# Window-shift copies moved from the ACT and SP queues into the GpSimd bias loop, with one completion semaphore per window slot

A Trainium2 kernel in raw Bass, reviewed for correctness before it was run.

## The reference

~~~python
import numpy as np
import jax
import jax.numpy as jnp
def _softmax(x, axis=-1):
    return jax.nn.softmax(x, axis=axis)
def _gelu(x):
    return jax.nn.gelu(x, approximate=True)
def _silu(x):
    return jax.nn.silu(x)
def _sigmoid(x):
    return jax.nn.sigmoid(x)
def _layernorm(x, axis=-1, eps=1e-05):
    m = jnp.mean(x, axis=axis, keepdims=True)
    v = jnp.var(x, axis=axis, keepdims=True)
    return (x - m) / jnp.sqrt(v + eps)
def _scatter_add(tgt, idx, src, axis=0):
    return tgt.at[idx].add(src)
def _segment_sum(src, seg, n):
    return jax.ops.segment_sum(src, seg, n)
kernel_name = 'mk_adaln_ffn_d1_seqx_r8_70fc4b'
def setup_inputs(seed: int=0):
    np.random.seed(seed)
    _w = jnp.asarray
    def _rec_inputs():
        import jax
        import jax.numpy as jnp
        _rk = jax.random.key(seed)
        x = -0.000125 + 0.9999 * jax.random.normal(jax.random.fold_in(_rk, 1), (64, 32, 512), jnp.float32)
        _lenS = 32 - jax.random.randint(jax.random.fold_in(_rk, 7), (64,), 0, max(1, 32 // 4) + 1, jnp.int32)
        _lenS2 = 32 - jax.random.randint(jax.random.fold_in(_rk, 8), (64,), 0, max(1, 32 // 4) + 1, jnp.int32)
        cond_128 = 0.0061147 + 1.02565 * jax.random.normal(jax.random.fold_in(_rk, 11), (64, 128), jnp.float32)
        fside_S_0 = -0.022604 + 0.987366 * jax.random.normal(jax.random.fold_in(_rk, 12), (32,), jnp.float32)
        return (x, cond_128, fside_S_0)
    x, cond_128, fside_S_0 = _rec_inputs()
    def _L0_cond_setup():
        import jax, jax.numpy as jnp
        import numpy as np
        from jax import lax
        N, C_IN, L = (32, 32, 512)
        C_OUT, K, GROUPS = (32, 9, 4)
        C_DIM, PAD, STRIDE = (128, 4, 1)
        key = jax.random.key(seed)
        k1, k2, k3, k4, k5 = jax.random.split(key, 5)
        x = jax.random.normal(k1, (N, C_IN, L), dtype=jnp.float32)
        c = jax.random.normal(k2, (N, C_DIM), dtype=jnp.float32)
        weight = jax.random.normal(k3, (C_OUT, C_IN // GROUPS, K), dtype=jnp.float32)
        c_weight = jax.random.normal(k4, (C_OUT, C_DIM), dtype=jnp.float32)
        bias = jax.random.normal(k5, (C_OUT,), dtype=jnp.float32)
        return {'x': x, 'c': c, 'weight': weight, 'c_weight': c_weight, 'bias': bias}
    _L0_cond_all = _L0_cond_setup()
    _L0_cond_in = {k: v for k, v in _L0_cond_all.items() if k in ('weight', 'c_weight')}
    del _L0_cond_all
    def _L0_ffn_setup():
        import jax, jax.numpy as jnp
        import numpy as np
        BATCH, TOK, DIM, OUT = (4, 256, 512, 512)
        E, R, TOP_K = (8, 16, 2)
        SCALING = 16.0 / R
        key = jax.random.key(seed)
        ks = jax.random.split(key, 6)
        return {'x': jax.random.normal(ks[0], (BATCH, TOK, DIM), dtype=jnp.float32), 'W_base': jax.random.normal(ks[1], (OUT, DIM), dtype=jnp.float32) / np.sqrt(DIM), 'b_base': jax.random.normal(ks[2], (OUT,), dtype=jnp.float32) * 0.01, 'W_gate': jax.random.normal(ks[3], (E, DIM), dtype=jnp.float32) * 0.01, 'A': jax.random.normal(ks[4], (E, R, DIM), dtype=jnp.float32) / np.sqrt(DIM), 'B': jax.random.normal(ks[5], (OUT, OUT // OUT * R * 0 + R), dtype=jnp.float32)[None].repeat(E, 0) * 0.0 + jax.random.normal(ks[5], (E, OUT, R), dtype=jnp.float32) * 0.02}
    _L0_ffn_all = _L0_ffn_setup()
    _L0_ffn_in = {k: v for k, v in _L0_ffn_all.items() if k in ('W_base', 'b_base', 'W_gate', 'A', 'B')}
    del _L0_ffn_all
    return {'x': x, 'cond_128': cond_128, 'fside_S_0': fside_S_0, 'L0_cond_weight': _L0_cond_in['weight'], 'L0_cond_c_weight': _L0_cond_in['c_weight'], 'L0_ffn_W_base': _L0_ffn_in['W_base'], 'L0_ffn_b_base': _L0_ffn_in['b_base'], 'L0_ffn_W_gate': _L0_ffn_in['W_gate'], 'L0_ffn_A': _L0_ffn_in['A'], 'L0_ffn_B': _L0_ffn_in['B']}
def reference(x, cond_128, fside_S_0, L0_cond_weight, L0_cond_c_weight, L0_ffn_W_base, L0_ffn_b_base, L0_ffn_W_gate, L0_ffn_A, L0_ffn_B):
    import jax
    import jax.numpy as jnp
    def _L0_cond_ref(x, c, weight, c_weight, bias):
        import jax, jax.numpy as jnp
        import numpy as np
        from jax import lax
        N, C_IN, L = (32, 32, 512)
        C_OUT, K, GROUPS = (32, 9, 4)
        C_DIM, PAD, STRIDE = (128, 4, 1)
        out = lax.conv_general_dilated(x, weight, window_strides=(STRIDE,), padding=[(PAD, PAD)], dimension_numbers=('NCH', 'OIH', 'NCH'), feature_group_count=GROUPS)
        ctx = jnp.einsum('nd,od->no', c, c_weight)
        out = out + ctx[:, :, None] + bias[None, :, None]
        return out
    def _L0_ffn_ref(x, W_base, b_base, W_gate, A, B):
        import jax, jax.numpy as jnp
        import numpy as np
        BATCH, TOK, DIM, OUT = (4, 256, 512, 512)
        E, R, TOP_K = (8, 16, 2)
        SCALING = 16.0 / R
        result = jnp.einsum('bnd,od->bno', x, W_base) + b_base
        logits = jnp.einsum('bnd,ed->bne', x, W_gate)
        probs = jax.nn.softmax(logits.astype(jnp.float32), axis=-1)
        top_p, top_i = jax.lax.top_k(probs, TOP_K)
        top_p = top_p / jnp.sum(top_p, axis=-1, keepdims=True)
        top_p = top_p.astype(x.dtype)
        route_w = jnp.sum(jax.nn.one_hot(top_i, E, dtype=x.dtype) * top_p[..., None], axis=-2)
        h = jnp.einsum('bnd,erd->bner', x, A)
        hw = h * route_w[..., None]
        delta = jnp.einsum('bner,eor->bno', hw, B)
        return result + delta * SCALING
    x = x + _L0_ffn_ref(_L0_cond_ref(x, cond_128, L0_cond_weight, L0_cond_c_weight, fside_S_0), L0_ffn_W_base, L0_ffn_b_base, L0_ffn_W_gate, L0_ffn_A, L0_ffn_B)
    return x
_drawn_inputs = setup_inputs
def setup_inputs(seed=0):
    import zlib
    import numpy as np
    out = dict(_drawn_inputs(seed))
    spreads = {}
    factors = {'L0_ffn_b_base': 64.0}
    for name, (base, spread) in spreads.items():
        noise = np.random.default_rng([zlib.crc32(name.encode()), seed]).standard_normal(out[name].shape)
        drawn = base * np.exp(spread * noise) if base else spread * noise
        out[name] = jnp.asarray(drawn.astype(out[name].dtype))
    for name, factor in factors.items():
        out[name] = (out[name] * factor).astype(out[name].dtype)
    return out
~~~

## The kernel before

This version passed the check below.

~~~python
from contextlib import ExitStack
import concourse.bass as bass
from concourse import mybir
ALU = mybir.AluOpType
ACT = mybir.ActivationFunctionType
AX = mybir.AxisListType
F32 = mybir.dt.float32
F32R = mybir.dt.float32r
P = 128
class Tile:
    def __init__(self, j, round=0, unroll=4):
        self.j, self.round, self.unroll = j, round, unroll
        self.k = unroll * round + j
        self.parity, self.slot = j % 2, j % 4
        self.before = unroll // 2 * round + j // 2
    def after(self, n):
        return Tile(self.j + n, self.round, self.unroll)
    def exists(self, tiles):
        return not isinstance(self.k, int) or 0 <= self.k < tiles
def for_tiles(eng, step, tiles, loop_first, rounds, unroll):
    for k in range(loop_first):
        step(Tile(k))
    with eng.Fori(0, rounds) as round:
        for j in range(unroll):
            step(Tile(loop_first + j, round, unroll))
    for k in range(loop_first + rounds * unroll, tiles):
        step(Tile(k))
def wait(eng, semaphore, value):
    if not isinstance(value, int) or value > 0:
        eng.wait_ge(semaphore, value)
def build(nc, x, cond, bias, conv_w, ctx_w, w_base, b_base, w_gate, lora_a, lora_b, out):
    N, CH, L = x.shape
    _, CG, TAPS = conv_w.shape
    G = CH // CG
    COND = cond.shape[1]
    OUT = w_base.shape[0]
    E, R, _ = lora_a.shape
    ER = E * R
    PH = 4
    Q = L // PH
    T = P // CH
    TG = T * G
    TILES = N // T
    BLK = (PH + TAPS - 1) // PH
    ROWS = PH * CG
    QP = Q + 2
    OB = OUT // P
    PADW = PH * BLK + PH
    NOBODY = -3.0e38
    TAKEN = 3.0e38
    STORE_LAG = 5
    SHIFT_LEAD = 2
    assert (Q, T, BLK, ROWS, E, ER, COND, OUT) == (P, 4, 3, 32, 8, P, P, 4 * P) and TILES % 2 == 0
    x_rows = x.rearrange("n c l -> (n c) l").rearrange("(k tg c) l -> k c tg l", tg=TG, c=CG)
    out_rows = out.rearrange("n c l -> (n c) l").rearrange("(k tg c) l -> k c tg l", tg=TG, c=CG)
    with ExitStack() as ctx:
        def sb(name, shape, dtype=F32):
            return ctx.enter_context(nc.sbuf_tensor(name, shape, dtype))
        def sem(name):
            return ctx.enter_context(nc.semaphore(name))
        def pair(name):
            return [sem(f"{name}_even"), sem(f"{name}_odd")]
        x_sb = sb("x_sb", [P, TILES, L])
        x_ph = [sb(f"x_ph{r}", [P, PH, Q]) for r in range(2)]
        win = [sb(f"win{r}", [P, TG * QP]) for r in range(4)]
        conv_sb = [sb(f"conv_sb{r}", [P, T, Q]) for r in range(2)]
        c_T = [sb(f"c_T{r}", [P, PH, P]) for r in range(2)]
        c_hi = [sb(f"c_hi{r}", [P, PH, P], F32R) for r in range(2)]
        c_lo = [sb(f"c_lo{r}", [P, PH, P], F32R) for r in range(2)]
        hw = [sb(f"hw{r}", [P, ER]) for r in range(2)]
        hw_hi = [sb(f"hw_hi{r}", [P, P], F32R) for r in range(2)]
        hw_lo = [sb(f"hw_lo{r}", [P, P], F32R) for r in range(2)]
        out_sb = [sb(f"out_sb{r}", [P, OUT]) for r in range(2)]
        neg_max = sb("neg_max", [P, 1])
        expo = sb("expo", [P, E])
        total = sb("total", [P, 1])
        inv_total = sb("inv_total", [P, 1])
        logits = sb("logits", [P, 2 * E])
        ranked = sb("ranked", [P, E])
        top2 = sb("top2", [P, E])
        rest = sb("rest", [P, 2 * E])
        is_chosen = sb("is_chosen", [P, E])
        chosen = sb("chosen", [P, E])
        chosen_sum = sb("chosen_sum", [P, 1])
        inv_chosen = sb("inv_chosen", [P, 1])
        ident = sb("ident", [P, P])
        ones = sb("ones", [1, N])
        b_bc = sb("b_bc", [P, OUT])
        w_nat = sb("w_nat", [P, OB, L])
        a_nat = sb("a_nat", [P, L])
        gate_nat = sb("gate_nat", [E, L])
        b_nat = sb("b_nat", [P, E, OB, R])
        b_ob = sb("b_ob", [P, OB, E, R])
        cond_nat = sb("cond_nat", [N, COND])
        ctxw_nat = sb("ctxw_nat", [CH, COND])
        bias_rep = sb("bias_rep", [1, G, PH, CG])
        taps_nat = sb("taps_nat", [CH, CG, TAPS])
        taps_pad = sb("taps_pad", [CH, CG, PADW])
        taps_win = sb("taps_win", [CH, BLK, PH, PH, CG])
        taps_T = sb("taps_T", [ROWS, BLK, PH, CH])
        conv_lhs = sb("conv_lhs", [P, G, PH, CG])
        w_hi = sb("w_hi", [P, PH, OUT], F32R)
        w_lo = sb("w_lo", [P, PH, OUT], F32R)
        ag_T = sb("ag_T", [P, PH, ER + E])
        b_hi = sb("b_hi", [P, OUT], F32R)
        b_lo = sb("b_lo", [P, OUT], F32R)
        cond_T = sb("cond_T", [COND, N])
        ctxw_rep = sb("ctxw_rep", [COND, G, PH, CG])
        ctx_T = sb("ctx_T", [P, N])
        bank = [ctx.enter_context(nc.psum_tensor(f"bank{i}", [P, 512], F32)) for i in range(8)]
        conv_ps, trans_ps, low_ps, y_ps = bank[0:2], bank[2:4], bank[4:6], bank[6:8]
        W_BANKS, B_BANK = (5, 6, 7, 5), 6
        H = slice(0, ER)
        LOGITS = slice(ER, ER + E)
        HW_T = slice(2 * P, 3 * P)
        x_loaded, shuffled, windowed, stored = pair("x_loaded"), pair("shuffled"), pair("windowed"), pair("stored")
        w_loaded, a_loaded, gate_loaded, b_loaded = sem("w_loaded"), sem("a_loaded"), sem("gate_loaded"), sem("b_loaded")
        b_ordered = sem("b_ordered")
        ctx_loaded, taps_loaded, bb_loaded = sem("ctx_loaded"), sem("taps_loaded"), sem("bb_loaded")
        ident_step, pads_zero, preset = sem("ident_step"), sem("pads_zero"), sem("preset")
        taps_step, tap_order = sem("taps_step"), sem("tap_order")
        prep_done, prep_kept = sem("prep_done"), sem("prep_kept")
        prep_lo = sem("prep_lo")
        by_phase, conv_done, conv_kept = sem("by_phase"), sem("conv_done"), sem("conv_kept")
        trans_done, c_T_ready = sem("trans_done"), sem("c_T_ready")
        c_hi_ready, c_lo_ready = sem("c_hi_ready"), sem("c_lo_ready")
        low_done, exp_done, route_step, hw_ready = sem("low_done"), sem("exp_done"), sem("route_step"), sem("hw_ready")
        hw_trans_done, hw_hi_ready, hw_lo_ready = sem("hw_trans_done"), sem("hw_hi_ready"), sem("hw_lo_ready")
        y_done, out_ready, biased = sem("y_done"), sem("out_ready"), sem("biased")
        ROUTE_STEPS = 9
        block = ctx.enter_context(nc.Block())
        def shift_window(eng, t):
            eng.wait_ge(shuffled[t.parity], 16 * PH * (t.before + 1))
            w, done = win[t.slot], windowed[t.parity]
            eng.dma_start(w[0:ROWS, 1:], w[ROWS:2 * ROWS, :-1]).then_inc(done, 16)
            eng.dma_start(w[2 * ROWS:3 * ROWS, :-1], w[ROWS:2 * ROWS, 1:]).then_inc(done, 16)
        @block.sync
        def _(sp):
            def load_x(t):
                sp.dma_start(x_sb[:, t.k, :], x_rows[t.k]).then_inc(x_loaded[t.parity], 16)
            def shuffle(t):
                wait(sp, conv_done, t.k - 3)
                for b in range(PH):
                    rows = win[t.slot][ROWS + b * CG:ROWS + (b + 1) * CG, :].rearrange("c (tg j) -> c tg j", j=QP)
                    sp.dma_start(rows[:, :, 1:1 + Q], x_ph[t.parity][:, b, :]).then_inc(shuffled[t.parity], 16)
            def store(t):
                sp.wait_ge(out_ready, t.k + 1)
                sp.dma_start(out_rows[t.k], out_sb[t.parity][:, :]).then_inc(stored[t.parity], 16)
            def step(t):
                sp.wait_ge(by_phase, t.k + 1)
                if t.after(2).exists(TILES):
                    load_x(t.after(2))
                if t.after(-STORE_LAG).exists(TILES):
                    store(t.after(-STORE_LAG))
                shuffle(t)
                if isinstance(t.k, int) and 1 <= t.k <= SHIFT_LEAD:
                    shift_window(sp, t.after(-1))
            load_x(Tile(0))
            load_x(Tile(1))
            sp.wait_ge(pads_zero, 1)
            for_tiles(sp, step, TILES, loop_first=STORE_LAG + 1, rounds=2, unroll=4)
            for k in range(TILES - STORE_LAG, TILES):
                store(Tile(k))
            for r in range(2):
                sp.wait_ge(stored[r], 16 * TILES // 2)
        @block.gpsimd
        def _(pool):
            pool.dma_start(cond_nat[:, :], cond).then_inc(ctx_loaded, 16)
            pool.dma_start(ctxw_nat[:, :], ctx_w).then_inc(ctx_loaded, 16)
            bias_src = bias.rearrange("(a g s o) -> a g s o", a=1, g=G, s=1).to_broadcast([1, G, PH, CG])
            pool.dma_start(bias_rep[:, :, :, :], bias_src).then_inc(ctx_loaded, 16)
            pool.dma_start(gate_nat[:, :], w_gate).then_inc(gate_loaded, 16)
            pool.dma_start(b_nat[:, :, :, :], lora_b.rearrange("e (p ob) r -> p e (ob r)", ob=OB)).then_inc(b_loaded, 16)
            pool.dma_start(b_bc[:, :], b_base.rearrange("(a o) -> a o", a=1).to_broadcast([P, OUT])).then_inc(bb_loaded, 16)
            pool.memset(ident[:, :], 0.0).then_inc(ident_step, 1)
            pool.wait_ge(ident_step, 1)
            pool.affine_select(out=ident[:, :], in_=ident[:, :], compare_op=ALU.not_equal, fill=1.0, base=0,
                               pattern=[[-1, P]], channel_multiplier=1).then_inc(ident_step, 1)
            pool.wait_ge(ident_step, 2)
            pool.memset(ones[:, :], 1.0).then_inc(preset, 1)
            pool.wait_ge(preset, 1)
            pool.wait_ge(b_loaded, 16)
            pool.tensor_copy(b_ob[:, :, :, :], b_nat[:, :, :, :].rearrange("p e ob r -> p ob e r")).then_inc(b_ordered, 1)
            pool.wait_ge(b_ordered, 1)
            pool.wait_ge(bb_loaded, 16)
            with pool.Fori(0, TILES) as k:
                pool.wait_ge(by_phase, k + 1)
                pool.tensor_tensor(x_sb[:, k, :], x_sb[:, k, :], b_bc[:, :], ALU.add).then_inc(biased, 1)
        @block.tensor
        def _(pe):
            pe.wait_ge(ident_step, 2)
            pe.wait_ge(ctx_loaded, 48)
            pe.transpose(bank[2][:, 0:N], cond_nat[:, :], ident[0:N, 0:N])
            pe.transpose(bank[2][:, N:N + CH], ctxw_nat[:, :], ident[0:CH, 0:CH]).then_inc(prep_done, 1)
            pe.wait_ge(prep_kept, 1)
            pe.wait_ge(preset, 1)
            pe.matmul(bank[2][:, 0:N], ctxw_rep[:, :, :, :], cond_T[:, :], start=True, stop=False)
            pe.matmul(bank[2][:, 0:N], bias_rep[:, :, :, :], ones[:, :], start=False, stop=True).then_inc(prep_done, 1)
            w_ph = w_nat[:, :, :].rearrange("p ob (q ph) -> p ob q ph", ph=PH)
            a_ph = a_nat[:, :].rearrange("p (q ph) -> p q ph", ph=PH)
            gate_ph = gate_nat[:, :].rearrange("p (q ph) -> p q ph", ph=PH)
            pe.wait_ge(a_loaded, 16)
            for ph in range(PH):
                last = pe.transpose(bank[3][:, ph * P:(ph + 1) * P], a_ph[:, :, ph], ident[:, :])
            last.then_inc(prep_done, 1)
            pe.wait_ge(gate_loaded, 16)
            for ph in range(PH):
                last = pe.transpose(bank[4][:, ph * E:(ph + 1) * E], gate_ph[:, :, ph], ident[0:E, 0:E])
            last.then_inc(prep_done, 1)
            pe.wait_ge(w_loaded, 16)
            for ph in range(PH):
                if ph == 3:
                    pe.wait_ge(prep_lo, 1)
                for ob in range(OB):
                    last = pe.transpose(bank[W_BANKS[ph]][:, ob * P:(ob + 1) * P], w_ph[:, ob, :, ph], ident[:, :])
                last.then_inc(prep_done, 1)
            def transpose_b():
                pe.wait_ge(b_ordered, 1)
                pe.wait_ge(prep_lo, 2)
                for ob in range(OB):
                    last = pe.transpose(bank[B_BANK][:, ob * P:(ob + 1) * P], b_ob[:, ob, :, :], ident[:, :])
                last.then_inc(prep_done, 1)
            def convolve(t):
                pe.wait_ge(windowed[t.parity], 32 * (t.before + 1))
                wait(pe, conv_kept, t.k - 1)
                rows = win[t.slot][0:BLK * ROWS, :].rearrange("p (t g j) -> p t g j", g=G, j=QP)
                for g in range(G):
                    last = pe.matmul(conv_ps[t.parity][g * 32:(g + 1) * 32, :], conv_lhs[0:BLK * ROWS, g, :, :],
                                     rows[:, :, g, 1:1 + Q], start=True, stop=True)
                last.then_inc(conv_done, 1)
            def transpose_c(t):
                pe.wait_ge(conv_kept, t.k + 1)
                wait(pe, c_hi_ready, t.k - 1)
                wait(pe, c_lo_ready, t.k - 1)
                for s in range(T):
                    last = pe.transpose(trans_ps[t.parity][:, s * P:(s + 1) * P], conv_sb[t.parity][:, s, :], ident[:, :])
                last.then_inc(trans_done, 1)
            def low_rank(t):
                pe.wait_ge(c_T_ready, t.k + 1)
                wait(pe, hw_lo_ready, t.k - 1)
                for ph in range(PH):
                    last = pe.matmul(low_ps[t.parity][:, 0:ER + E], c_T[t.parity][:, ph, :], ag_T[:, ph, :],
                                     start=(ph == 0), stop=(ph == PH - 1))
                last.then_inc(low_done, 1)
            def base(t):
                y, hi, lo = y_ps[t.parity], c_hi[t.parity], c_lo[t.parity]
                wait(pe, out_ready, t.k - 1)
                pe.wait_ge(c_hi_ready, t.k + 1)
                for ph in range(PH):
                    pe.matmul(y[:, :], hi[:, ph, :], w_hi[:, ph, :], start=(ph == 0), stop=False)
                    pe.matmul(y[:, :], hi[:, ph, :], w_lo[:, ph, :], start=False, stop=False)
                pe.wait_ge(c_lo_ready, t.k + 1)
                for ph in range(PH):
                    pe.matmul(y[:, :], lo[:, ph, :], w_hi[:, ph, :], start=False, stop=False)
            def transpose_hw(t):
                pe.wait_ge(hw_ready, t.k + 1)
                pe.transpose(low_ps[t.parity][:, HW_T], hw[t.parity][:, :], ident[:, :]).then_inc(hw_trans_done, 1)
            def experts(t):
                y, hi, lo = y_ps[t.parity], hw_hi[t.parity], hw_lo[t.parity]
                pe.wait_ge(hw_hi_ready, t.k + 1)
                pe.matmul(y[:, :], hi[:, :], b_hi[:, :], start=False, stop=False)
                pe.matmul(y[:, :], hi[:, :], b_lo[:, :], start=False, stop=False)
                pe.wait_ge(hw_lo_ready, t.k + 1)
                pe.matmul(y[:, :], lo[:, :], b_hi[:, :], start=False, stop=True).then_inc(y_done, 1)
            def step(t):
                low_rank(t)
                if t.after(-1).exists(TILES):
                    experts(t.after(-1))
                if t.after(1).exists(TILES):
                    transpose_c(t.after(1))
                base(t)
                if t.after(2).exists(TILES):
                    convolve(t.after(2))
                transpose_hw(t)
            pe.wait_ge(taps_step, 3)
            convolve(Tile(0))
            transpose_b()
            transpose_c(Tile(0))
            convolve(Tile(1))
            pe.wait_ge(prep_kept, 9)
            pe.wait_ge(prep_lo, 5)
            for_tiles(pe, step, TILES, loop_first=2, rounds=3, unroll=4)
            experts(Tile(TILES - 1))
        @block.scalar
        def _(act):
            act.dma_start(taps_nat[:, :, :], conv_w).then_inc(taps_loaded, 16)
            act.dma_start(a_nat[:, :], lora_a.rearrange("e r l -> (e r) l")).then_inc(a_loaded, 16)
            act.dma_start(w_nat[:, :, :], w_base.rearrange("(ob p) l -> p ob l", p=P)).then_inc(w_loaded, 16)
            act.wait_ge(prep_done, 1)
            act.copy(cond_T[:, :], bank[2][:, 0:N])
            cw = bank[2][:, N:N + CH].rearrange("d (g s o) -> d g s o", g=G, s=1).to_broadcast([COND, G, PH, CG])
            act.copy(ctxw_rep[:, :, :, :], cw).then_inc(prep_kept, 1)
            act.wait_ge(prep_done, 2)
            act.copy(ctx_T[:, :], bank[2][:, 0:N]).then_inc(prep_kept, 1)
            act.wait_ge(prep_done, 3)
            act.copy(ag_T[:, :, 0:ER], bank[3][:, :].rearrange("q (ph e) -> q ph e", ph=PH)).then_inc(prep_kept, 1)
            act.wait_ge(prep_done, 4)
            act.copy(ag_T[:, :, ER:ER + E], bank[4][:, 0:PH * E].rearrange("q (ph e) -> q ph e", ph=PH)).then_inc(prep_kept, 1)
            for ph in range(PH):
                act.wait_ge(prep_done, 5 + ph)
                act.copy(w_hi[:, ph, :], bank[W_BANKS[ph]][:, :]).then_inc(prep_kept, 1)
            act.wait_ge(prep_done, 5 + PH)
            act.copy(b_hi[:, :].rearrange("k (p ob) -> k ob p", ob=OB),
                     bank[B_BANK][:, :].rearrange("k (ob p) -> k ob p", ob=OB)).then_inc(prep_kept, 1)
            def exponentials(t):
                act.wait_ge(route_step, ROUTE_STEPS * t.k + 2)
                act.activation(expo[:, :], low_ps[t.parity][:, LOGITS], ACT.Exp, bias=neg_max[:, :],
                               accum_out=total[:, :]).then_inc(exp_done, 1)
            def keep_c(t):
                act.wait_ge(trans_done, t.k + 1)
                src = trans_ps[t.parity][:, :].rearrange("q (tg ph o) -> q ph o tg", ph=PH, o=CG)
                act.copy(c_T[t.parity][:, :, :].rearrange("q ph (o tg) -> q ph o tg", o=CG), src).then_inc(c_T_ready, 1)
                act.copy(c_hi[t.parity][:, :, :].rearrange("q ph (o tg) -> q ph o tg", o=CG), src).then_inc(c_hi_ready, 1)
            def keep_hw_hi(t):
                act.wait_ge(hw_trans_done, t.k + 1)
                wait(act, y_done, t.k - 1)
                act.copy(hw_hi[t.parity][:, :], low_ps[t.parity][:, HW_T]).then_inc(hw_hi_ready, 1)
            def step(t):
                exponentials(t)
                if t.after(SHIFT_LEAD).exists(TILES):
                    shift_window(act, t.after(SHIFT_LEAD))
                if t.after(1).exists(TILES):
                    keep_c(t.after(1))
                keep_hw_hi(t)
            keep_c(Tile(0))
            for_tiles(act, step, TILES, loop_first=1, rounds=3, unroll=4)
        @block.vector
        def _(dve):
            def split_phases(t):
                dve.wait_ge(x_loaded[t.parity], 16 * (t.before + 1))
                wait(dve, shuffled[t.parity], 16 * PH * t.before)
                dve.tensor_copy(x_ph[t.parity][:, :, :],
                                x_sb[:, t.k, :].rearrange("p (q ph) -> p ph q", ph=PH)).then_inc(by_phase, 1)
            def keep_conv(t):
                dve.wait_ge(conv_done, t.k + 1)
                wait(dve, trans_done, t.k - 1)
                add = ctx_T[:, bass.ds(T * t.k, T)].unsqueeze(2).to_broadcast([P, T, Q])
                dve.tensor_tensor(conv_sb[t.parity][:, :, :], conv_ps[t.parity][:, :].rearrange("p (t q) -> p t q", t=T),
                                  add, ALU.add).then_inc(conv_kept, 1)
            def route(t):
                def step_done(n):
                    dve.wait_ge(route_step, ROUTE_STEPS * t.k + n)
                def did(ins):
                    ins.then_inc(route_step, 1)
                dve.wait_ge(low_done, t.k + 1)
                did(dve.tensor_copy(logits[:, 0:E], low_ps[t.parity][:, LOGITS]))
                step_done(1)
                did(dve.tensor_reduce(neg_max[:, :], logits[:, 0:E], AX.X, ALU.max, negate=True))
                did(dve.max(ranked[:, :], logits[:, 0:E]))
                step_done(3)
                did(dve.tensor_copy(top2[:, 0:2], ranked[:, 0:2]))
                dve.wait_ge(exp_done, t.k + 1)
                step_done(4)
                did(dve.reciprocal(inv_total[:, :], total[:, :]))
                did(dve.match_replace(rest[:, :], top2[:, :], logits[:, :], TAKEN))
                step_done(6)
                did(dve.tensor_tensor(is_chosen[:, :], logits[:, 0:E], rest[:, 0:E], ALU.not_equal))
                step_done(7)
                did(dve.scalar_tensor_tensor(out=chosen[:, :], in0=expo[:, :], scalar=inv_total[:, :],
                                             in1=is_chosen[:, :], op0=ALU.mult, op1=ALU.mult,
                                             accum_out=chosen_sum[:, :]))
                step_done(8)
                did(dve.reciprocal(inv_chosen[:, :], chosen_sum[:, :]))
                step_done(9)
                wait(dve, hw_trans_done, t.k - 1)
                dve.scalar_tensor_tensor(
                    out=hw[t.parity][:, :].rearrange("p (e r) -> p e r", e=E),
                    in0=low_ps[t.parity][:, H].rearrange("p (e r) -> p e r", e=E), scalar=inv_chosen[:, :],
                    in1=chosen[:, :].unsqueeze(2).to_broadcast([P, E, R]), op0=ALU.mult, op1=ALU.mult).then_inc(hw_ready, 1)
            def finish(t):
                dve.wait_ge(y_done, t.k + 1)
                dve.wait_ge(biased, t.k + 1)
                wait(dve, stored[t.parity], 16 * t.before)
                dve.tensor_tensor(out_sb[t.parity][:, :], y_ps[t.parity][:, :], x_sb[:, t.k, :], ALU.add).then_inc(out_ready, 1)
            def keep_c_lo(t):
                dve.wait_ge(c_hi_ready, t.k + 1)
                src = trans_ps[t.parity][:, :].rearrange("q (tg ph o) -> q ph o tg", ph=PH, o=CG)
                hi = c_hi[t.parity][:, :, :].bitcast(F32).rearrange("q ph (o tg) -> q ph o tg", o=CG)
                dve.tensor_tensor(c_lo[t.parity][:, :, :].rearrange("q ph (o tg) -> q ph o tg", o=CG), src, hi,
                                  ALU.subtract).then_inc(c_lo_ready, 1)
            def keep_hw_lo(t):
                dve.wait_ge(hw_hi_ready, t.k + 1)
                dve.tensor_tensor(hw_lo[t.parity][:, :], low_ps[t.parity][:, HW_T], hw_hi[t.parity][:, :].bitcast(F32),
                                  ALU.subtract).then_inc(hw_lo_ready, 1)
            def step(t):
                if t.after(1).exists(TILES):
                    keep_conv(t.after(1))
                if t.after(-1).exists(TILES):
                    keep_hw_lo(t.after(-1))
                route(t)
                if t.after(-1).exists(TILES):
                    finish(t.after(-1))
                if t.after(1).exists(TILES):
                    keep_c_lo(t.after(1))
                if t.after(4).exists(TILES):
                    split_phases(t.after(4))
            for r in range(4):
                edges = win[r][ROWS:2 * ROWS, :].rearrange("p (tg j) -> p tg j", j=QP)
                dve.memset(edges[:, :, 0:1], 0.0)
                last = dve.memset(edges[:, :, QP - 1:QP], 0.0)
            last.then_inc(pads_zero, 1)
            dve.memset(taps_pad[:, :, :], 0.0).then_inc(taps_step, 1)
            dve.memset(logits[:, :], NOBODY).then_inc(taps_step, 1)
            dve.memset(top2[:, :], NOBODY)
            split_phases(Tile(0))
            split_phases(Tile(1))
            dve.wait_ge(taps_loaded, 16)
            dve.wait_ge(taps_step, 2)
            dve.tensor_copy(taps_pad[:, :, PH - 1:PH - 1 + TAPS], taps_nat[:, :, :]).then_inc(tap_order, 1)
            dve.wait_ge(tap_order, 1)
            for ph in range(PH):
                src = taps_pad[:, :, PH - 1 - ph:PH - 1 - ph + BLK * PH].rearrange("o c (a b) -> o a b c", a=BLK)
                last = dve.tensor_copy(taps_win[:, :, ph, :, :], src)
            last.then_inc(tap_order, 1)
            dve.wait_ge(tap_order, 2)
            dve.transpose(taps_T[:, :, :, :].rearrange("p a h o -> p (a h o)"),
                          taps_win[:, :, :, :, :].rearrange("o a h b c -> o (a h b c)")).then_inc(tap_order, 1)
            dve.wait_ge(tap_order, 3)
            for a in range(BLK):
                src = taps_T[:, a, :, :].rearrange("p h (g o) -> p g h o", g=G)
                last = dve.tensor_copy(conv_lhs[a * ROWS:(a + 1) * ROWS, :, :, :], src)
            last.then_inc(taps_step, 1)
            def keep_lo(lo, hi, ps, n):
                dve.wait_ge(prep_kept, n)
                dve.tensor_tensor(lo, ps, hi.bitcast(F32), ALU.subtract).then_inc(prep_lo, 1)
            for ph in range(PH):
                keep_lo(w_lo[:, ph, :], w_hi[:, ph, :], bank[W_BANKS[ph]][:, :], 5 + ph)
            keep_conv(Tile(0))
            keep_lo(b_lo[:, :].rearrange("k (p ob) -> k ob p", ob=OB), b_hi[:, :].rearrange("k (p ob) -> k ob p", ob=OB),
                    bank[B_BANK][:, :].rearrange("k (ob p) -> k ob p", ob=OB), 5 + PH)
            split_phases(Tile(2))
            keep_c_lo(Tile(0))
            split_phases(Tile(3))
            for_tiles(dve, step, TILES, loop_first=4, rounds=4, unroll=2)
            keep_hw_lo(Tile(TILES - 1))
            finish(Tile(TILES - 1))
_INS = ["x", "cond_128", "fside_S_0", "L0_cond_weight", "L0_cond_c_weight", "L0_ffn_W_base", "L0_ffn_b_base",
        "L0_ffn_W_gate", "L0_ffn_A", "L0_ffn_B"]
def kernel(**inputs):
    import numpy as _np
    import concourse.bacc as _bacc
    from concourse.bass_utils import run_bass_kernel_spmd as _run
    nc = _bacc.Bacc("TRN2", target_bir_lowering=False, num_devices=1)
    arrays, args = {}, []
    for name in _INS:
        a = _np.ascontiguousarray(inputs[name])
        arrays[f"in_{name}_dram"] = a
        args.append(nc.dram_tensor(f"in_{name}_dram", a.shape, mybir.dt.from_np(a.dtype), kind="ExternalInput").ap())
    shape = inputs["x"].shape
    args.append(nc.dram_tensor("out_0_dram", shape, F32, kind="ExternalOutput").ap())
    build(nc, *args)
    r = _run(nc, [arrays], core_ids=[0])
    return r.results[0]["out_0_dram"]
~~~

## The change

The two SBUF-to-SBUF copies that build the shifted blocks of each convolution window leave the ACT queue (and, for the first tiles, the SP queue) and are issued by GpSimd. GpSimd's residual-bias loop becomes a four-way unrolled loop that waits for the shuffle, adds the bias and starts the copies. ACT's loop then spends its issue slots on activations only, and the copies can run further ahead, within the four window slots. Since tiles of the same parity may now overlap in their copies, `windowed` becomes four semaphores, one per slot, counted by a new `laps` field.

~~~diff
--- before.py
+++ after.py
@@ -12,8 +12,9 @@
         self.j, self.round, self.unroll = j, round, unroll
         self.k = unroll * round + j
         self.parity, self.slot = j % 2, j % 4
         self.before = unroll // 2 * round + j // 2
+        self.laps = unroll // 4 * round + j // 4
     def after(self, n):
         return Tile(self.j + n, self.round, self.unroll)
     def exists(self, tiles):
         return not isinstance(self.k, int) or 0 <= self.k < tiles
@@ -48,9 +49,8 @@
     PADW = PH * BLK + PH
     NOBODY = -3.0e38
     TAKEN = 3.0e38
     STORE_LAG = 5
-    SHIFT_LEAD = 2
     assert (Q, T, BLK, ROWS, E, ER, COND, OUT) == (P, 4, 3, 32, 8, P, P, 4 * P) and TILES % 2 == 0
     x_rows = x.rearrange("n c l -> (n c) l").rearrange("(k tg c) l -> k c tg l", tg=TG, c=CG)
     out_rows = out.rearrange("n c l -> (n c) l").rearrange("(k tg c) l -> k c tg l", tg=TG, c=CG)
     with ExitStack() as ctx:
@@ -112,9 +112,10 @@
         W_BANKS, B_BANK = (5, 6, 7, 5), 6
         H = slice(0, ER)
         LOGITS = slice(ER, ER + E)
         HW_T = slice(2 * P, 3 * P)
-        x_loaded, shuffled, windowed, stored = pair("x_loaded"), pair("shuffled"), pair("windowed"), pair("stored")
+        x_loaded, shuffled, stored = pair("x_loaded"), pair("shuffled"), pair("stored")
+        windowed = [sem(f"windowed{r}") for r in range(4)]
         w_loaded, a_loaded, gate_loaded, b_loaded = sem("w_loaded"), sem("a_loaded"), sem("gate_loaded"), sem("b_loaded")
         b_ordered = sem("b_ordered")
         ctx_loaded, taps_loaded, bb_loaded = sem("ctx_loaded"), sem("taps_loaded"), sem("bb_loaded")
         ident_step, pads_zero, preset = sem("ident_step"), sem("pads_zero"), sem("preset")
@@ -128,13 +129,8 @@
         hw_trans_done, hw_hi_ready, hw_lo_ready = sem("hw_trans_done"), sem("hw_hi_ready"), sem("hw_lo_ready")
         y_done, out_ready, biased = sem("y_done"), sem("out_ready"), sem("biased")
         ROUTE_STEPS = 9
         block = ctx.enter_context(nc.Block())
-        def shift_window(eng, t):
-            eng.wait_ge(shuffled[t.parity], 16 * PH * (t.before + 1))
-            w, done = win[t.slot], windowed[t.parity]
-            eng.dma_start(w[0:ROWS, 1:], w[ROWS:2 * ROWS, :-1]).then_inc(done, 16)
-            eng.dma_start(w[2 * ROWS:3 * ROWS, :-1], w[ROWS:2 * ROWS, 1:]).then_inc(done, 16)
         @block.sync
         def _(sp):
             def load_x(t):
                 sp.dma_start(x_sb[:, t.k, :], x_rows[t.k]).then_inc(x_loaded[t.parity], 16)
@@ -152,10 +148,8 @@
                     load_x(t.after(2))
                 if t.after(-STORE_LAG).exists(TILES):
                     store(t.after(-STORE_LAG))
                 shuffle(t)
-                if isinstance(t.k, int) and 1 <= t.k <= SHIFT_LEAD:
-                    shift_window(sp, t.after(-1))
             load_x(Tile(0))
             load_x(Tile(1))
             sp.wait_ge(pads_zero, 1)
             for_tiles(sp, step, TILES, loop_first=STORE_LAG + 1, rounds=2, unroll=4)
@@ -182,11 +176,16 @@
             pool.wait_ge(b_loaded, 16)
             pool.tensor_copy(b_ob[:, :, :, :], b_nat[:, :, :, :].rearrange("p e ob r -> p ob e r")).then_inc(b_ordered, 1)
             pool.wait_ge(b_ordered, 1)
             pool.wait_ge(bb_loaded, 16)
-            with pool.Fori(0, TILES) as k:
-                pool.wait_ge(by_phase, k + 1)
-                pool.tensor_tensor(x_sb[:, k, :], x_sb[:, k, :], b_bc[:, :], ALU.add).then_inc(biased, 1)
+            def step(t):
+                pool.wait_ge(by_phase, t.k + 1)
+                pool.wait_ge(shuffled[t.parity], 16 * PH * (t.before + 1))
+                pool.tensor_tensor(x_sb[:, t.k, :], x_sb[:, t.k, :], b_bc[:, :], ALU.add).then_inc(biased, 1)
+                w, done = win[t.slot], windowed[t.slot]
+                pool.dma_start(w[0:ROWS, 1:], w[ROWS:2 * ROWS, :-1]).then_inc(done, 16)
+                pool.dma_start(w[2 * ROWS:3 * ROWS, :-1], w[ROWS:2 * ROWS, 1:]).then_inc(done, 16)
+            for_tiles(pool, step, TILES, loop_first=0, rounds=4, unroll=4)
         @block.tensor
         def _(pe):
             pe.wait_ge(ident_step, 2)
             pe.wait_ge(ctx_loaded, 48)
@@ -220,9 +219,9 @@
                 for ob in range(OB):
                     last = pe.transpose(bank[B_BANK][:, ob * P:(ob + 1) * P], b_ob[:, ob, :, :], ident[:, :])
                 last.then_inc(prep_done, 1)
             def convolve(t):
-                pe.wait_ge(windowed[t.parity], 32 * (t.before + 1))
+                pe.wait_ge(windowed[t.slot], 32 * (t.laps + 1))
                 wait(pe, conv_kept, t.k - 1)
                 rows = win[t.slot][0:BLK * ROWS, :].rearrange("p (t g j) -> p t g j", g=G, j=QP)
                 for g in range(G):
                     last = pe.matmul(conv_ps[t.parity][g * 32:(g + 1) * 32, :], conv_lhs[0:BLK * ROWS, g, :, :],
@@ -316,10 +315,8 @@
                 wait(act, y_done, t.k - 1)
                 act.copy(hw_hi[t.parity][:, :], low_ps[t.parity][:, HW_T]).then_inc(hw_hi_ready, 1)
             def step(t):
                 exponentials(t)
-                if t.after(SHIFT_LEAD).exists(TILES):
-                    shift_window(act, t.after(SHIFT_LEAD))
                 if t.after(1).exists(TILES):
                     keep_c(t.after(1))
                 keep_hw_hi(t)
             keep_c(Tile(0))
~~~

## The check

The check is the build for the chip, then a run in the instruction-level simulator with its race detector on. The run must end, and the outputs must be finite and agree with the reference within bounds. The ways it can end:

A. it passes
B. a data race: two accesses to the same memory (SBUF, PSUM or DRAM) that nothing orders, a PSUM bank conflict among them
C. a semaphore race: a wait that different increments can meet, or an increment or clear that is not ordered with a wait and can change what the wait sees
D. deadlock or hang: instructions wait on each other for ever, whether the build finds the cycle, the simulator stops, or the run times out
E. NaN or inf turns up in an output or on the way
F. wrong values: finite, but they differ from the reference by more than the check allows
G. a read of memory that was never written or still holds another tile's data, or an access out of bounds
H. the build refuses the kernel: no space, an operand or instruction that the hardware rules do not allow, or a check of the builder such as low-precision accumulation
I. the chip stops the program with an error

## The review, before the run

There are 64/4 = 16 tiles. The change touches `win`, `windowed`, the waits on `shuffled`, and the progress of `biased`.

**Per-slot counts.** Each tile adds 32 to `windowed[t.slot]`, and PE waits for `32 * (t.laps + 1)`.
- In the PE loop, `convolve(t.after(2))` has j = 4..7, so `laps` is round + 1. That equals k // 4 for k = 4·round + j, and the last k is 8 + 7 = 15.
- The Python-level tiles have `laps` = j // 4. The final count per slot is 128.
- GpSimd covers j = 0..3 over four rounds, so every tile is issued once and the tail range is empty.

**Could tile t+4 satisfy tile t's wait on `windowed`?** Its copies need `shuffled` for t+4. `shuffle(t+4)` waits for `conv_done` ≥ t+1, which follows PE's wait for tile t. The increments of two laps cannot mix.

**Could tile t+2 satisfy GpSimd's wait on `shuffled[t.parity]`?** `shuffle(t+2)` needs `by_phase` ≥ t+3. `split_phases(t+2)` first waits for `16 * PH * t.before`, which is exactly tile t's full count. All four DMAs of t have landed before t+2 adds anything.

**Window memory.**
- The copies read rows 32–63 after the GpSimd wait on `shuffled`. The pad memsets are ordered before that by `pads_zero` on SP.
- Overwriting the outer rows is safe: convolve(t-4) → `conv_done` → SP shuffle → `shuffled` → GpSimd.
- Overwriting the middle rows is safe: the copies reach `windowed`, then PE, then `conv_done`, then SP.
- PE reads the middle rows through the chain `shuffled` → GpSimd → `windowed`, which replaces the old chain through ACT.
- Column 0 of the upper block and the last column of the lower block are never written. `rows[:, :, g, 1:1 + Q]` does not read them.

**Ordering that ACT's copies might have supplied by accident.** The bank reuses have their own waits: `hw_lo_ready` for `low_ps`, `c_hi_ready` and `c_lo_ready` for `trans_ps`, `conv_kept` for `conv_ps`, `out_ready` for `y_ps`. In preparation, `prep_lo` ≥ 1 implies `prep_kept` ≥ 5, which covers ACT's reads of banks 2 to 4 before `transpose_c(Tile(0))`.

**Deadlock at the start.** GpSimd reaches its loop after waits on its own DMAs and setup work only. `convolve(Tile(0))` needs `split_phases(Tile(0))`, issued before any DVE wait on PE, and SP's first shuffle. Tile 2's split waits for `prep_kept` ≥ 9, which needs `transpose_b`. That follows convolve(0) and precedes convolve(2).

**Deadlock in steady state.** `biased` for t now also needs `shuffled` for t. SP step t waits for finish(t-5) in DVE step t-4 and for convolve(t-4) in PE step t-6. The consumers of GpSimd's step t are convolve(t) in PE step t-2 and finish(t) in DVE step t+1, so these edges point backwards. GpSimd waits only on `by_phase` and `shuffled`.

**Bias add.** It still follows the `by_phase` wait, so the unbiased x has been split first. `finish` still waits for `biased`. Each x tile has its own place in `x_sb`.

**Build.** No reference to `shift_window` or `SHIFT_LEAD` remains. The copies do not transpose, so the GpSimd queue can take them. The Trainium skill's DMA page says a DMA issued there posts all 16 increments, which matches the counts. There are 43 semaphores, under the 256 on the core, of which some are reserved. The dynamic `x_sb[:, t.k, :]` index has the same form as on DVE.

**Numerics** are untouched: the copies move the same bytes.

**Least trusted place.** `self.laps = unroll // 4 * round + j // 4` is also computed on DVE, where unroll is 2, giving `0 * round`. That value is wrong as a lap count, but DVE never reads `laps` or `slot`. Only an expression layer that rejects a zero factor would refuse it. The second doubt is descriptor space on the GpSimd queue, but each copy is only 32 rows of 8316 contiguous bytes.

Chances: A 88%, B 3%, C 2%, D 2%, E 0.5%, F 1%, G 0.5%, H 2.5%, I 0.5%.

Forecast: A

## The result

The version passed the check.

## Which parts matter

Each of these was run through the same check:

- the change without its part at lines 116 to 136 (from `x_loaded, shuffled, windowed, stored = pair("x_loaded"), pair("shuffle`) of the kernel before: was refused by the build ("IndexError: list index out of range /   line 164, in build: @block.gpsimd /   line 191, in _: for_tiles(pool, step, TILES, loop_first=0, rounds=4, unroll=4)")
- the change without its part at lines 186 to 188 (from `with pool.Fori(0, TILES) as k:`) of the kernel before: deadlocked ("DeadlockException: Deadlock detected! / simulate(): machine quiescent with 31 timeline(s) still parked — deadlock: /   core 0 I-1301: parked on SemWait { wait: SyncWait { sync_type: semaphore, id: 126, ant_name: Some("by_phase"), wait_mode: sem_ge_reg, wait_value: None, wait_reg: Some("Pool_tmp_271") }, receive_overhead_ns: 8 }")

## Why

**The new issuer is the only issuer.** The change deletes `shift_window` from SP and ACT, so the copies in GpSimd's `step` are the only writers of window rows 0–31 and 64–95. The run without the GpSimd part deadlocked and confirms this.

Code order explains its message. PE reaches `convolve(Tile(0))` and waits on `windowed[0]` for 32, which nothing increments. DVE has issued `split_phases` for tiles 0 and 1, and later stops at `keep_conv(Tile(0))`, which needs `conv_done` ≥ 1. That line stands before `split_phases(Tile(2))`, so `by_phase` stays at 2.

The old GpSimd loop passes k = 0 and 1 and asks for 3 at k = 2. The printed wait on `by_phase` is therefore the far end of the chain. The missing copies are its start. The message prints no register value, so the trip comes from the count above.

**One semaphore per slot.** The old copies for tile t+2 followed `exponentials(t)`. That wait goes back through `low_done` to PE's `low_rank(t)`, which stands after `convolve(t)` in PE order. So PE had already passed its wait for tile t before t+2 could add to the same parity semaphore.

From t = 1 on, GpSimd has no such link. It issues t, t+1 and t+2 as soon as their shuffles land, and `shuffle(t+2)` asks for `conv_done` ≥ t-1. The `by_phase` wait before it reaches back to `keep_conv(t-1)`, that is `conv_done` ≥ t, which is still short of `convolve(t)`. Copies of t and t+2 can be in flight together. For t = 0 they cannot, because `split_phases(Tile(2))` stands after `keep_conv(Tile(0))`. With `windowed` as a pair indexed by parity, an increment from t+2 could have helped to meet PE's wait for t. That variant was not run.

The run without the semaphore part does not test it either. It kept a list of two while GpSimd already used `windowed[t.slot]`, so slot 2 gave "IndexError: list index out of range" at build.

**Laps on a slot.** Tiles t and t+4 share a semaphore. `wait(sp, conv_done, t.k - 3)` makes the shuffle of t+4 wait for `conv_done` ≥ t+1, which follows PE's wait for t. GpSimd's copies of t+4 follow that shuffle.

PE's value `32 * (t.laps + 1)` is right in the loop: `t.after(2)` has j = 4..7, so `laps` is round + 1, and k runs up to 15. Keeping `t.before` there would have asked for 64 at tile 2, where only 32 would ever arrive before PE moved on, and PE would have hung (not run).

**The wait on `shuffled`.** GpSimd waits for `16 * PH * (t.before + 1)`, all four DMAs of tile t. Tile t+2 cannot contribute: `shuffle(t+2)` waits for `by_phase` ≥ t+3, and `split_phases(t+2)` first waits for that same full count.

**Bias and progress.** The add still follows `by_phase`, so x is split before the bias enters. `biased` for t now also depends on the shuffle of t. SP's step t needs `split_phases(t)`, which DVE issues in step t-4 or before its loop, `finish(t-5)` and `convolve(t-4)`. All stand before `convolve(t)` and `finish(t)`, so no cycle forms.

**The zero factor.** DVE uses `unroll=2`, so in its loop `laps` is `0 * round + j // 4`. The build accepted it, and DVE never reads the field.

**Not settled.** The runs show that both parts are needed and that the whole passes. They do not test each ordering alone, and they show no timing, so whether the move saves time is open.

## On a chip

The pass says nothing about speed: the Trainium skill's page "SBUF — State Buffer" says a DMA issued from GpSimd has its descriptors written by the GpSimd cores, which are locked out while VectorE holds the shared port pair in a 2-port mode. The shift copies may therefore start late on a chip; whether the simulator models this is not shown. The semaphore waits in the code do not depend on that timing, and no chip run is shown.

## The review in hindsight

The forecast of A was right. The deciding steps were the per-slot count, with `laps` as round + 1 for j = 4..7, and the check that `shuffle(t+4)` waits for `conv_done` ≥ t+1, so two laps cannot mix on one semaphore. The backward-edge argument closed the new dependence of `biased` on `shuffled`.

The least trusted place, `self.laps` on DVE with `0 * round`, was a fair doubt about the build, and the run answered it.

One gap is real. The review never worked out why a pair of semaphores would no longer do. From t = 1 on, tiles t and t+2 can now have copies in flight together, which the old position after `exponentials(t)` excluded. The verdict did not need this step, but without it the reason given under The change for the four semaphores stays unchecked.

## What to carry to other kernels

When copies move to another queue, list what their old position ordered for free, and check whether two transfers that were one after the other can now be in flight together. The Trainium skill's page "DMA: Bandwidth & Descriptors" asks for one semaphore per in-flight slot, because a later DMA's early increments can fill an earlier one's count. Then check that some queue still issues the work: with the new issuer left out, the tool named a GpSimd wait on `by_phase`, several links away from the copies that were missing.
